# A change to a kernel

A Trainium2 kernel in Tile. Each change is traced through the code before it is run; then its result is given, and at the end why.

## The inputs

The reference program's inputs, by name, type and shape:

~~~text
x: float32 [32, 64, 256]
cond_1024: float32 [32, 256]
L0_cond_W: float32 [256, 512]
L0_cond_b: float32 [256]
L0_cond_alpha: float32 [256]
L0_ffn_W_A: float32 [8, 64, 256]
L0_ffn_W_B: float32 [8, 512, 64]
L0_ffn_W_up: float32 [8, 512, 256]
L0_ffn_W_down: float32 [8, 256, 512]
L1_cond_Wx: float32 [256, 256]
L1_cond_Wh: float32 [256, 256]
L1_cond_b: float32 [256]
L1_ffn_w1: float32 [1024, 256]
L1_ffn_w2: float32 [256, 1024]
~~~

## The kernel

This version passes the check below.

~~~python
from contextlib import ExitStack
import concourse.bass as bass
import concourse.tile as tile
from concourse import mybir
from concourse._compat import with_exitstack
from concourse.masks import make_identity
F32 = mybir.dt.float32
BF = mybir.dt.bfloat16
I32 = mybir.dt.int32
U32 = mybir.dt.uint32
AF = mybir.ActivationFunctionType
ALU = mybir.AluOpType
AX = mybir.AxisListType
PSUM = bass.MemoryType.PSUM
DRAM = bass.MemoryType.DRAM
SP = mybir.EngineType.SP
P = 128
B, T, D = 32, 64, 256
KC = D // P
TB = 256
NB = B * T // TB
NS = TB // B
TT = TB // P
E, R, F = 8, 64, 512
FC = F // P
NTT = NB * TT
ZR = TB + P
REG = B * T + P
NT = (2 * B * T - E) // P + E
DONE = [max(0, 2 * TB // P * (k + 1) - E + 1) for k in range(NB - 1)] + [NT]
NS_T = NT - 2 * B * T // P
ROWS = E * REG + NS_T * P
RW = D + 2
YROWS = 2 * B * T
G = 4
GW = P // G
WBC = F // 2
WAC = KC * P
STEP = 1.6
AHEAD = 3
WB = AHEAD + 2
XB = AHEAD + 4
HID = 1024
HC = HID // P
EPS = 1e-5
MAGIC = 1.5 * 2.0**23
@with_exitstack
def two_layer_kernel(
    ctx: ExitStack,
    tc: tile.TileContext,
    x_tok: bass.AP,
    x_t: bass.AP,
    cond_t: bass.AP,
    w_c: bass.AP,
    b_c: bass.AP,
    alpha: bass.AP,
    w_a: bass.AP,
    w_b: bass.AP,
    w_up: bass.AP,
    w_dn: bass.AP,
    w_x: bass.AP,
    w_h: bass.AP,
    b_h: bass.AP,
    w1: bass.AP,
    w2: bass.AP,
    out: bass.AP,
):
    nc = tc.nc
    const = ctx.enter_context(tc.tile_pool(name="const", bufs=1))
    keep = ctx.enter_context(tc.tile_pool(name="keep", bufs=1))
    blk = ctx.enter_context(tc.tile_pool(name="blk", bufs=3))
    work = ctx.enter_context(tc.tile_pool(name="work", bufs=3))
    small = ctx.enter_context(tc.tile_pool(name="small", bufs=4))
    wts_p = ctx.enter_context(tc.tile_pool(name="wts_p", bufs=WB))
    dram = ctx.enter_context(tc.tile_pool(name="dram", bufs=1, space=DRAM))
    ps_s = ctx.enter_context(tc.tile_pool(name="ps_s", bufs=2, space=PSUM))
    ps_g = ctx.enter_context(tc.tile_pool(name="ps_g", bufs=1, space=PSUM))
    ps_u = ctx.enter_context(tc.tile_pool(name="ps_u", bufs=1, space=PSUM))
    ps_m = ctx.enter_context(tc.tile_pool(name="ps_m", bufs=3, space=PSUM))
    def load(ap, tag, eng=None):
        t = const.tile(list(ap.shape), F32, tag=tag, name=tag)
        (eng or nc.sync).dma_start(out=t, in_=ap)
        return t
    def load_bias(ap, tag):
        t = const.tile([3 * 32, D], F32, tag=tag, name=tag)
        nc.vector.memset(t, 0.0)
        for i in range(3):
            nc.scalar.dma_start(out=t[32 * i : 32 * i + 1, :], in_=ap)
        return t
    xT = {}
    def load_xT(k):
        xT[k] = blk.tile([P, KC, TB], F32, tag="xT", name=f"xT{k}")
        nc.sync.dma_start(out=xT[k], in_=x_t[:, k])
    bc3 = load_bias(b_c, "bc")
    condT = load(cond_t, "condT", nc.scalar)
    al = load(alpha, "al", nc.scalar)
    bh_f = load_bias(b_h, "bh")
    wc = const.tile([P, 2 * KC, D], F32, tag="wc", name="wc")
    nc.sync.dma_start(out=wc[:, KC : 2 * KC], in_=w_c[:, KC : 2 * KC])
    load_xT(0)
    nc.sync.dma_start(out=wc[:, 0:KC], in_=w_c[:, 0:KC])
    def split3(t, tag):
        out3 = const.tile([3 * 32, D], BF, tag=f"{tag}3", name=f"{tag}3")
        part = small.tile([3 * 32, D], BF, tag="part3", name="part3", bufs=1)
        for i in range(3):
            rows = slice(32 * i, 32 * (i + 1))
            nc.vector.tensor_copy(part, t)
            nc.vector.tensor_copy(out3[rows, :], part[rows, :])
            if i < 2:
                nc.vector.tensor_tensor(t, t, part, ALU.subtract)
        return out3
    ones3 = const.tile([3 * 32, TB], BF, tag="ones3", name="ones3")
    nc.vector.memset(ones3, 1.0)
    bc3 = split3(bc3, "bc")
    leak1 = const.tile([P, KC], F32, tag="leak1", name="leak1")
    nc.vector.tensor_scalar(leak1, al, -1.0, 1.0, ALU.mult, ALU.add)
    leak = const.tile([P, KC, B], F32, tag="leak", name="leak")
    nc.vector.tensor_copy(leak, leak1.unsqueeze(2).to_broadcast([P, KC, B]))
    load_xT(1)
    wa = load(w_a, "wa")
    wx, wh, w1f, bh3 = [None] * 4
    ident = const.tile([P, P], F32, tag="ident", name="ident")
    make_identity(nc, ident)
    ident_b = const.tile([P, P], BF, tag="identb", name="ident_b")
    nc.vector.tensor_copy(ident_b, ident)
    ones = const.tile([P, TB], F32, tag="ones", name="ones")
    nc.gpsimd.memset(ones, 1.0)
    ones_b = const.tile([P, P], BF, tag="onesb", name="ones_b")
    nc.gpsimd.memset(ones_b, 1.0)
    before_f = const.tile([P, P], F32, tag="before_f", name="before_f")
    nc.gpsimd.affine_select(
        out=before_f, in_=ones[:, 0:P], pattern=[[1, P]], compare_op=ALU.is_gt,
        fill=0.0, base=0, channel_multiplier=-1,
    )
    before = const.tile([P, P], BF, tag="before", name="before")
    nc.vector.tensor_copy(before, before_f)
    half = const.tile([P, TT, 2], F32, tag="half", name="half")
    nc.gpsimd.memset(half, 0.5)
    eid = const.tile([P, E], F32, tag="eid", name="eid")
    ebase = const.tile([P, E], F32, tag="ebase", name="ebase")
    tno = const.tile([1, NT], F32, tag="tno", name="tno")
    tnoP = const.tile([1, NT], F32, tag="tnoP", name="tnoP")
    given = keep.tile([1, E], F32, tag="given", name="given")
    base = keep.tile([1, E + 1], F32, tag="base", name="base")
    cum = keep.tile([1, E + 1], F32, tag="cum", name="cum")
    htok = keep.tile([P, NTT, 2, RW], F32, tag="htok", name="htok")
    zrow = keep.tile([P, RW], F32, tag="zrow", name="zrow")
    def more_constants():
        nc.gpsimd.iota(eid, [[1, E]], channel_multiplier=0, allow_small_or_imprecise_dtypes=True)
        nc.gpsimd.iota(ebase, [[REG, E]], channel_multiplier=0, allow_small_or_imprecise_dtypes=True)
        nc.gpsimd.iota(tno, [[1, NT]], channel_multiplier=0, allow_small_or_imprecise_dtypes=True)
        nc.gpsimd.iota(tnoP, [[P, NT]], channel_multiplier=0, allow_small_or_imprecise_dtypes=True)
        nc.gpsimd.memset(given, 0.0)
        nc.gpsimd.iota(
            base, [[REG, E + 1]], channel_multiplier=0, allow_small_or_imprecise_dtypes=True
        )
        nc.gpsimd.memset(cum, 0.0)
        nc.gpsimd.iota(
            htok[:, :, :, D].bitcast(I32), [[P, NTT], [B * T, 2]], channel_multiplier=1
        )
        nc.gpsimd.memset(zrow, 0.0)
        nc.gpsimd.iota(
            zrow[:, D : D + 1].bitcast(I32), [[0, 1]], base=YROWS, channel_multiplier=0
        )
    magic = const.tile([P, 1], F32, tag="magic", name="magic")
    nc.gpsimd.memset(magic, MAGIC)
    xg_rows = dram.tile([ROWS, RW], F32, tag="xg_rows", name="xg_rows")
    yd_rows = dram.tile([YROWS, D], F32, tag="yd_rows", name="yd_rows")
    w_ab = dram.tile([E, P, WBC + WAC], F32, tag="w_ab", name="w_ab")
    spare = []
    def rest():
        nonlocal wx, wh, w1f, bh3
        more_constants()
        spare.append(
            nc.sync.dma_start(
                out=xg_rows[E * REG :, :].rearrange("(i p) d -> p i d", p=P),
                in_=zrow.unsqueeze(1).to_broadcast([P, NS_T, RW]),
            )
        )
        for par in range(2):
            for h in range(2):
                nc.sync.dma_start(
                    out=w_ab[par::2, h * R : (h + 1) * R, 0:WBC].rearrange("q r f -> r q f"),
                    in_=w_b[par * R : (par + 1) * R, :, h * WBC : (h + 1) * WBC],
                )
        for kc in range(KC):
            for h in range(2):
                c0 = WBC + kc * P + h * R
                nc.sync.dma_start(
                    out=w_ab[:, :, c0 : c0 + R].rearrange("e p r -> p e r"),
                    in_=wa[:, kc, :].rearrange("p (e r) -> p e r", e=E),
                )
        wx = load(w_x, "wx")
        wh = load(w_h, "wh")
        bh3 = split3(bh_f, "bh")
        w1f = load(w1, "wf")
    hs, hs2 = {}, {}
    def prefill(pst, w, w0, bias3, src):
        for c in range(KC):
            cols = slice(c * P, (c + 1) * P)
            nc.tensor.matmul(
                pst[:, c, :], bias3[:, cols], ones3,
                start=(c == 0), stop=False, skip_group_check=True,
            )
            for kc in range(KC):
                nc.tensor.matmul(
                    pst[:, c, :], w[:, w0 + kc, cols], src[:, kc, :],
                    start=False, stop=(kc == KC - 1), skip_group_check=True,
                )
                yield 0.55
    def recur(pst, w, hp, t):
        s = slice(t * B, (t + 1) * B)
        for c in range(KC):
            for kc in range(KC):
                for j in range(G):
                    f = c * P + j * GW
                    nc.tensor.matmul(
                        pst[j * GW : (j + 1) * GW, c, s], w[:, kc, f : f + GW], hp[:, kc, :],
                        start=False, stop=(kc == KC - 1), skip_group_check=True,
                    )
    ps1 = {}
    def pre1(k):
        ps1[k] = ps_s.tile([P, KC, TB], F32, tag="s1", name=f"s1_{k}")
        yield from prefill(ps1[k], wc, KC, bc3, xT[k])
    def pre1_first():
        ps1[0] = ps_s.tile([P, KC, TB], F32, tag="s1", name="s1_0")
        for a, b in ((0, 1), (1, 3), (3, NS)):
            s = slice(a * B, b * B)
            for c in range(KC):
                cols = slice(c * P, (c + 1) * P)
                nc.tensor.matmul(
                    ps1[0][:, c, s], bc3[:, cols], ones3[:, s],
                    start=(c == 0 and a == 0), stop=False, skip_group_check=True,
                )
                for kc in range(KC):
                    nc.tensor.matmul(
                        ps1[0][:, c, s], wc[:, KC + kc, cols], xT[0][:, kc, s],
                        start=False, stop=(kc == KC - 1), skip_group_check=True,
                    )
            yield 1.5
    def step1(k, t):
        if t == 0:
            hs[k] = blk.tile([P, KC, TB], F32, tag="hs", name=f"hs{k}")
        s = slice(t * B, (t + 1) * B)
        if t:
            hp = hs[k][:, :, (t - 1) * B : t * B]
        else:
            hp = hs[k - 1][:, :, TB - B : TB] if k else condT
        v = small.tile([P, KC, B], F32, tag="v", name="v")
        nc.vector.tensor_tensor(v, hp, leak, ALU.mult)
        recur(ps1[k], wc, hp, t)
        g = small.tile([P, KC, B], F32, tag="g", name="g")
        nc.scalar.activation(g, ps1[k][:, :, s], AF.Sigmoid)
        gz = small.tile([P, KC, B], F32, tag="gz", name="gz")
        nc.vector.tensor_tensor(gz, g, xT[k][:, :, s], ALU.mult)
        pre = small.tile([P, KC, B], F32, tag="pre", name="pre")
        nc.vector.tensor_tensor(pre, gz, v, ALU.add)
        nc.scalar.activation(hs[k][:, :, s], pre, AF.Tanh)
    taken = keep.tile([P, E], BF, tag="taken", name="taken")
    nc.gpsimd.memset(taken, 0.0)
    scatters, fetches, zeros = [], [], []
    def route(k):
        sc = small.tile([P, TT, E], F32, tag="sc", name="sc")
        for tt in range(TT):
            cols = slice(tt * P, (tt + 1) * P)
            pg = ps_m.tile([P, E * R], F32, tag="m", name="pg")
            for kc in range(KC):
                nc.tensor.matmul(
                    pg, hs[k][:, kc, cols], wa[:, kc, :],
                    start=(kc == 0), stop=(kc == KC - 1),
                )
                if kc == 0:
                    yield 0.9
            sq = work.tile([P, E, R], F32, tag="sq", name="sq", bufs=2)
            nc.scalar.activation(sq, pg.rearrange("p (e r) -> p e r", e=E), AF.Square)
            nc.vector.tensor_reduce(sc[:, tt, :], sq, AX.X, ALU.add)
            yield 0.9
        top = small.tile([P, TT, E], F32, tag="top", name="top")
        best = small.tile([P, TT, E], U32, tag="best", name="best")
        for tt in range(TT):
            nc.vector.max(top[:, tt, :], sc[:, tt, :])
            nc.vector.max_index(best[:, tt, :], top[:, tt, :], sc[:, tt, :])
        root = small.tile([P, TT, 2], F32, tag="root", name="root")
        nc.gpsimd.tensor_tensor(root, top[:, :, 0:2], half, ALU.pow)
        dif = small.tile([P, TT, 2], F32, tag="dif", name="dif")
        for i in range(2):
            nc.gpsimd.tensor_tensor(dif[:, :, i], root[:, :, i], root[:, :, 1 - i], ALU.subtract)
        bestf = small.tile([P, TT * 2], F32, tag="bestf", name="bestf")
        nc.vector.tensor_copy(bestf.rearrange("p (t i) -> p t i", t=TT), best[:, :, 0:2])
        sel = small.tile([P, TT * 2, E], F32, tag="sel", name="sel")
        nc.vector.tensor_tensor(
            sel, eid.unsqueeze(1).to_broadcast([P, TT * 2, E]),
            bestf.unsqueeze(2).to_broadcast([P, TT * 2, E]), ALU.is_equal,
        )
        both = small.tile([P, TT, E], BF, tag="both", name="both")
        sel4 = sel.rearrange("p (t i) e -> p t i e", t=TT)
        nc.vector.tensor_tensor(both, sel4[:, :, 0, :], sel4[:, :, 1, :], ALU.add)
        for tt in range(TT):
            cols = slice(tt * P, (tt + 1) * P)
            pt = ps_m.tile([P, D], F32, tag="m", name="pth")
            for c in range(KC):
                nc.tensor.transpose(pt[:, c * P : (c + 1) * P], hs[k][:, c, cols], ident)
            nc.scalar.activation(
                htok[:, k * TT + tt, :, 0:D], pt.unsqueeze(1).to_broadcast([P, 2, D]), AF.Copy
            )
            yield 0.8
        pr = ps_m.tile([P, TT, E], F32, tag="m", name="prk")
        for tt in range(TT):
            nc.tensor.matmul(pr[:, tt, :], ones_b, taken, start=True, stop=False)
            for u in range(tt):
                nc.tensor.matmul(pr[:, tt, :], ones_b, both[:, u, :], start=False, stop=False)
            nc.tensor.matmul(pr[:, tt, :], before, both[:, tt, :], start=False, stop=True)
        for tt in range(TT):
            nc.vector.tensor_tensor(taken, taken, both[:, tt, :], ALU.add)
        row = small.tile([P, TT, E], F32, tag="row", name="row")
        nc.vector.tensor_tensor(row, pr, ebase.unsqueeze(1).to_broadcast([P, TT, E]), ALU.add)
        mine = small.tile([P, TT * 2, E], F32, tag="mine", name="mine")
        mine4 = mine.rearrange("p (t i) e -> p t i e", t=TT)
        for i in range(2):
            nc.vector.tensor_tensor(mine4[:, :, i, :], sel4[:, :, i, :], row, ALU.mult)
        slot = small.tile([P, TT * 2], I32, tag="slot", name="slot")
        slot_f = small.tile([P, TT * 2], F32, tag="slot_f", name="slot_f")
        nc.vector.tensor_reduce(slot_f, mine, AX.X, ALU.add)
        nc.vector.tensor_copy(slot, slot_f)
        nc.scalar.activation(htok[:, k * TT : (k + 1) * TT, :, D + 1], dif, AF.Sigmoid)
        yield 0.8
        for tt in range(TT):
            for i in range(2):
                j = tt * 2 + i
                scatter(k, htok[:, k * TT + tt, i, :], slot[:, j : j + 1])
        yield 0.1
    def scatter(k, rows, slot):
        s = nc.gpsimd.indirect_dma_start(
            out=xg_rows[:, :],
            out_offset=bass.IndirectOffsetOnAxis(ap=slot, axis=0),
            in_=rows, in_offset=None, bounds_check=E * REG - 1, oob_is_err=True,
        )
        for _, other in scatters + [(k, z) for z in spare]:
            tc.declare_no_dep(s.ins, other.ins, reason="rows of their own")
        for k0, other in fetches:
            if k0 < k:
                tc.declare_no_dep(s.ins, other.ins, reason="tiles that were full before")
        scatters.append((k, s))
    tables, first, ready = {}, [], [0]
    def make_table(k):
        m = DONE[k] - ready[0]
        if not m:
            return
        pc = ps_m.tile([P, E], F32, tag="m", name="pc")
        nc.tensor.matmul(pc, ones_b, taken, start=True, stop=True)
        last = k == NB - 1
        te = small.tile([1, E], F32, tag="te", name="te")
        up = 0.5 - 0.5 / P
        nc.vector.tensor_scalar(te, pc[0:1, :], 1.0 / P, up if last else -up, ALU.mult, ALU.add)
        nc.vector.tensor_scalar(te, te, MAGIC, -MAGIC, ALU.add, ALU.add)
        nc.vector.tensor_tensor(te, te, given, ALU.subtract)
        nc.vector.tensor_tensor_scan(cum[:, 1:], ones[0:1, 0:E], te, 0.0, ALU.mult, ALU.add)
        step = small.tile([1, E], F32, tag="step", name="step")
        nc.vector.tensor_tensor(step, base[:, 1:], base[:, 0:E], ALU.subtract)
        nc.vector.scalar_tensor_tensor(step, te, -float(P), step, ALU.mult, ALU.add)
        past = small.tile([1, m, E], F32, tag="past", name="past")
        nc.vector.tensor_tensor(
            past, cum[:, 1:].unsqueeze(1).to_broadcast([1, m, E]),
            tno[:, 0:m].unsqueeze(2).to_broadcast([1, m, E]), ALU.is_le,
        )
        tab = small.tile([1, 2, m], F32, tag="tab", name="tab")
        nc.vector.tensor_reduce(tab[:, 0, :], past, AX.X, ALU.add)
        nc.vector.tensor_tensor(past, past, step.unsqueeze(1).to_broadcast([1, m, E]), ALU.mult)
        nc.vector.tensor_reduce(tab[:, 1, :], past, AX.X, ALU.add)
        nc.vector.scalar_tensor_tensor(
            tab[:, 1, :], tnoP[:, 0:m], base[:, 0:1], tab[:, 1, :], ALU.add, ALU.add
        )
        nc.vector.tensor_scalar(tab[:, 0, :], tab[:, 0, :], float(E - 1), None, ALU.min)
        tables[k] = keep.tile([1, 2, m], I32, tag=f"table{k}", name=f"table{k}")
        nc.vector.tensor_copy(tables[k], tab)
        if k == NB - 2:
            zslot = small.tile([1, E], I32, tag="zslot", name="zslot", bufs=1)
            nc.vector.tensor_tensor(zslot, pc[0:1, :], ebase[0:1, :], ALU.add)
            zeros.extend(range(E))
            zeros.append(zslot)
        if not last:
            nc.vector.tensor_scalar(cum, cum, float(m), None, ALU.min)
            used = small.tile([1, E], F32, tag="used", name="used")
            nc.vector.tensor_tensor(used, cum[:, 1:], cum[:, 0:E], ALU.subtract)
            nc.vector.tensor_tensor(given, given, used, ALU.add)
            nc.vector.scalar_tensor_tensor(
                base[:, 0:E], used, float(P), base[:, 0:E], ALU.mult, ALU.add
            )
        first.extend((k, j) for j in range(m))
        ready[0] = DONE[k]
    behind = []
    def write_zeros(n):
        for _ in range(min(n, len(zeros) - 1)):
            e = zeros.pop(0)
            r_e = nc.values_load(
                zeros[-1][0:1, e : e + 1], [SP], min_val=e * REG, max_val=e * REG + B * T - TB,
                skip_runtime_bounds_check_because="a count of at most the tokens before",
            )
            z = nc.sync.dma_start(
                out=xg_rows[bass.ds(r_e, ZR), :].rearrange("(q p) d -> p q d", p=P),
                in_=zrow.unsqueeze(1).to_broadcast([P, ZR // P, RW]),
            )
            for other in [x for _, x in scatters + fetches] + behind + spare:
                tc.declare_no_dep(z.ins, other.ins, reason="rows nobody had so far")
            behind.append(z)
    wab, wue, wde, xg, xgT, ghT, aT, ys = {}, {}, {}, {}, {}, {}, {}, {}
    def t_load(i):
        k, j = first[i]
        e_i = nc.values_load(
            tables[k][0:1, 0, j : j + 1], [SP], min_val=0, max_val=E - 1,
            skip_runtime_bounds_check_because="held to E - 1 when the table is made",
        )
        r_i = nc.values_load(
            tables[k][0:1, 1, j : j + 1], [SP], min_val=0, max_val=ROWS - P,
            skip_runtime_bounds_check_because="tiles start in a region or in the spare one",
        )
        xg[i] = wts_p.tile([P, RW], F32, tag="xg", name=f"xg{i}", bufs=XB)
        f = nc.sync.dma_start(out=xg[i], in_=xg_rows[bass.ds(r_i, P), :])
        for k0, other in scatters:
            if k0 > k:
                tc.declare_no_dep(f.ins, other.ins, reason="a tile that was full before")
        if k < NB - 1:
            for other in behind + spare:
                tc.declare_no_dep(f.ins, other.ins, reason="a tile that was full before")
        fetches.append((k, f))
        wab[i] = wts_p.tile([P, WBC + WAC], F32, tag="wab", name=f"wab{i}")
        nc.sync.dma_start(out=wab[i], in_=w_ab[bass.ds(e_i, 1)].rearrange("o p c -> (o p) c"))
        wue[i] = wts_p.tile([P, KC, F], F32, tag="wue", name=f"wue{i}")
        nc.sync.dma_start(out=wue[i], in_=w_up[:, bass.ds(e_i, 1)].rearrange("p o k f -> p (o k) f"))
        wde[i] = wts_p.tile([P, FC, D], F32, tag="wde", name=f"wde{i}")
        nc.sync.dma_start(out=wde[i], in_=w_dn[:, bass.ds(e_i, 1)].rearrange("p o c d -> p (o c) d"))
    def t_turn(i):
        pt = ps_m.tile([P, KC, P], F32, tag="m", name="ptx")
        for c in range(KC):
            nc.tensor.transpose(pt[:, c, :], xg[i][:, c * P : (c + 1) * P], ident)
        xgT[i] = work.tile([P, KC, P], F32, tag="xgT", name=f"xgT{i}")
        nc.vector.tensor_copy(xgT[i], pt)
    def t_gh(i):
        pt = ps_m.tile([P, P], F32, tag="m", name="pgh")
        for kc in range(KC):
            nc.tensor.matmul(
                pt, wab[i][:, WBC + kc * P : WBC + (kc + 1) * P], xgT[i][:, kc, :],
                start=(kc == 0), stop=(kc == KC - 1),
            )
        ghT[i] = work.tile([P, P], F32, tag="ghT", name=f"ghT{i}")
        nc.vector.tensor_copy(ghT[i], pt)
    sls, stores = {}, []
    def t_g(i):
        g = ps_g.tile([P, 2, F], F32, tag="g", name="g")
        for j in range(FC // 2):
            for h in range(2):
                rows = slice(h * R, (h + 1) * R)
                nc.tensor.matmul(
                    g[:, h, j * P : (j + 1) * P],
                    wab[i][rows, j * P : (j + 1) * P], ghT[i][rows, :],
                    start=True, stop=True,
                )
        gv = g[:, :, 0 : 2 * P]
        sg = work.tile([P, 2, 2 * P], F32, tag="sg", name="sg", bufs=2)
        nc.scalar.activation(sg, gv, AF.Sigmoid)
        sls[i] = work.tile([P, 2, 2 * P], F32, tag="sl", name="sl", bufs=2)
        nc.vector.tensor_tensor(sls[i], sg, gv, ALU.mult)
    def t_up(i):
        u = ps_u.tile([P, FC, P], F32, tag="u", name="u")
        for f in range(FC):
            for kc in range(KC):
                nc.tensor.matmul(
                    u[:, f, :], wue[i][:, kc, f * P : (f + 1) * P], xgT[i][:, kc, :],
                    start=(kc == 0), stop=(kc == KC - 1),
                )
            if f == 1:
                yield
        aT[i] = work.tile([P, FC, P], F32, tag="a", name=f"a{i}", bufs=2)
        nc.vector.tensor_tensor(
            aT[i], sls[i].rearrange("p h (j c) -> p (h j) c", c=P), u, ALU.mult
        )
    def t_down(i):
        y = ps_m.tile([P, D], F32, tag="m", name="y")
        for f in range(FC):
            nc.tensor.matmul(
                y, aT[i][:, f, :], wde[i][:, f, :],
                start=(f == 0), stop=(f == FC - 1),
            )
            if f == 1:
                yield
        ys[i] = work.tile([P, D], F32, tag="ys", name=f"ys{i}")
        nc.scalar.activation(ys[i], y, AF.Identity, scale=xg[i][:, D + 1 : D + 2])
        s = nc.gpsimd.indirect_dma_start(
            out=yd_rows[:, :],
            out_offset=bass.IndirectOffsetOnAxis(ap=xg[i][:, D : D + 1].bitcast(I32), axis=0),
            in_=ys[i][:, :], in_offset=None, bounds_check=YROWS - 1, oob_is_err=False,
        )
        for other in stores:
            tc.declare_no_dep(s.ins, other.ins, reason="rows of their own, or read by nobody")
        stores.append(s)
    def tiles():
        loaded = 0
        for j in range(-2, NT + 1):
            while ready[0] < min(j + 3, NT):
                yield None
            while loaded < min(j + 1 + AHEAD, ready[0]):
                t_load(loaded)
                loaded += 1
            if 0 <= j < NT:
                t_g(j)
                yield 0.7
                for _ in t_up(j):
                    yield 0.9
                yield 0.9
            if 0 <= j + 1 < NT:
                t_gh(j + 1)
            if j + 2 < NT:
                t_turn(j + 2)
            yield 0.9
            if 0 <= j - 1:
                for _ in t_down(j - 1):
                    yield 0.9
                yield 0.9
    acc, yk = {}, {}
    def fetch(k):
        acc[k] = wts_p.tile([P, TT, D], F32, tag="wab", name=f"acc{k}")
        nc.sync.dma_start(out=acc[k], in_=x_tok[:, k])
        yk[k] = wts_p.tile([P, 2, TT, D], F32, tag="wde", name=f"yk{k}")
        for i in range(2):
            r0 = i * B * T + k * TB
            nc.sync.dma_start(
                out=yk[k][:, i], in_=yd_rows[r0 : r0 + TB, :].rearrange("(t p) d -> p t d", p=P)
            )
    def combine(k):
        for i in range(2):
            nc.vector.tensor_tensor(acc[k], acc[k], yk[k][:, i], ALU.add)
    ps2 = {}
    xn, pre2 = {}, {}
    def x_turn(k):
        xn[k] = work.tile([P, KC, TB], F32, tag="xn", name="xn", bufs=2)
        pt = ps_m.tile([P, KC, TB], F32, tag="m", name="pt")
        for c in range(KC):
            for tt in range(TT):
                nc.tensor.transpose(
                    pt[:, c, tt * P : (tt + 1) * P], acc[k][:, tt, c * P : (c + 1) * P], ident
                )
        nc.scalar.activation(xn[k], pt, AF.Copy)
    def x_mm(k, i):
        if i == 0:
            ps2[k] = ps_s.tile([P, KC, TB], F32, tag="s1", name=f"s2_{k}")
            pre2[k] = prefill(ps2[k], wx, 0, bh3, xn[k])
        next(pre2[k], None)
    def step2(k, t):
        if t == 0:
            hs2[k] = blk.tile([P, KC, TB], F32, tag="hs", name=f"hs2_{k}")
        s = slice(t * B, (t + 1) * B)
        if t:
            hp = hs2[k][:, :, (t - 1) * B : t * B]
        else:
            hp = hs2[k - 1][:, :, TB - B : TB] if k else condT
        recur(ps2[k], wh, hp, t)
        nc.scalar.activation(hs2[k][:, :, s], ps2[k][:, :, s], AF.Tanh)
    wq, ws_ = {}, {}
    def quant_w(name, src):
        if src is None:
            src = load(w2.rearrange("p (k a) d -> p k (a d)", k=KC), "wf", nc.gpsimd)
            yield
            yield
        n1, n2 = src.shape[1], src.shape[2]
        part = small.tile([P, 1], F32, tag="part", name="part")
        nc.vector.tensor_reduce(part, src, AX.XY, ALU.add, apply_absolute_value=True)
        pm = ps_m.tile([P, 1], F32, tag="m", name="pm")
        nc.tensor.matmul(pm, ones[:, 0:P], part, start=True, stop=True)
        s = const.tile([P, 1], F32, tag=f"s_{name}", name=f"s_{name}")
        nc.vector.tensor_scalar(s, pm, 1.0 / (P * n1 * n2), EPS, ALU.mult, ALU.max)
        inv = small.tile([P, 1], F32, tag="inv", name="inv")
        nc.vector.reciprocal(inv, s)
        q = const.tile([P, n1, n2], BF, tag=f"q_{name}", name=f"q_{name}")
        wq[name] = q if name == "w1" else q.rearrange("p k (a d) -> p (k a) d", d=D)
        ws_[name] = s
        yield
        nc.vector.tensor_scalar(src, src, inv, 1.0, ALU.mult, ALU.min)
        yield
        nc.vector.tensor_scalar(src, src, -1.0, MAGIC, ALU.max, ALU.add)
        yield
        nc.vector.tensor_scalar(q, src, -MAGIC, None, ALU.add)
        yield
    def scales(am, s_w, tag):
        n = am.shape[1]
        nc.vector.tensor_scalar(am, am, EPS, None, ALU.max)
        sc = small.tile([P, n], F32, tag=f"qs{tag}", name="qs")
        nc.vector.reciprocal(sc, am)
        nc.vector.tensor_scalar(sc, sc, 127.0, None, ALU.mult)
        dq = small.tile([P, n], F32, tag=f"dq{tag}", name="dq")
        nc.vector.tensor_scalar(dq, am, 1.0 / 127.0, s_w, ALU.mult, ALU.mult)
        return sc, dq
    def integers(r, src, sc, tag):
        n = src.shape[-1]
        nc.scalar.activation(r, src, AF.Identity, bias=magic, scale=sc)
        q = work.tile([P, n], BF, tag=f"q{tag}", name="q", bufs=2)
        nc.vector.tensor_scalar(q, r, -MAGIC, 127.0, ALU.add, ALU.min)
        return q
    h1, dq1, q1, q1T, q2, dq2, am2, q2T = {}, {}, {}, {}, {}, {}, {}, {}
    def a_in(k):
        ph = ps_m.tile([P, TT, D], F32, tag="m", name="ph")
        for tt in range(TT):
            for c in range(KC):
                nc.tensor.transpose(
                    ph[:, tt, c * P : (c + 1) * P], hs2[k][:, c, tt * P : (tt + 1) * P], ident
                )
        am = small.tile([P, TT], F32, tag="ama", name="am")
        nc.vector.tensor_reduce(am, ph, AX.X, ALU.max, apply_absolute_value=True)
        sc, dq1[k] = scales(am, ws_["w1"], "a")
        r = work.tile([P, TT, D], F32, tag="ra", name="r", bufs=1)
        q1[k] = [integers(r[:, tt], ph[:, tt], sc[:, tt : tt + 1], "a") for tt in range(TT)]
    def a_turn(k):
        pt = ps_m.tile([P, TT, KC, P], BF, tag="m", name="ptb")
        for tt in range(TT):
            for c in range(KC):
                nc.tensor.transpose(pt[:, tt, c, :], q1[k][tt][:, c * P : (c + 1) * P], ident_b)
        q1T[k] = work.tile([P, TT, KC, P], BF, tag="qTa", name="qT", bufs=2)
        nc.vector.tensor_scalar(q1T[k], pt, -128.0, None, ALU.max)
    def a_mm(k, tt, o):
        if o == 0:
            h1[k, tt] = wts_p.tile([P, HID], F32, tag="wue", name="h1")
            pm1[0] = ps_g.tile([P, HID // 512, 512], F32, tag="g", name="pm1")
        cols = slice(o * 512, (o + 1) * 512)
        for kc in range(KC):
            nc.tensor.matmul(
                pm1[0][:, o, :], q1T[k][:, tt, kc, :], wq["w1"][:, kc, cols],
                start=(kc == 0), stop=(kc == KC - 1),
            )
        nc.scalar.activation(
            h1[k, tt][:, cols], pm1[0][:, o, :], AF.Gelu, scale=dq1[k][:, tt : tt + 1]
        )
    pm1 = [None]
    def b_max(k, tt):
        am2[k, tt] = small.tile([P, 1], F32, tag="amb", name="am")
        nc.vector.tensor_reduce(
            am2[k, tt], h1[k, tt], AX.X, ALU.max, apply_absolute_value=True
        )
    def b_int(k, tt):
        sc, dq2[k, tt] = scales(am2[k, tt], ws_["w2"], "b")
        q2[k, tt] = integers(h1[k, tt], h1[k, tt], sc, "b")
    def b_turn(k, tt):
        pt = ps_m.tile([P, HC, P], BF, tag="m", name="ptb")
        for c in range(HC):
            nc.tensor.transpose(pt[:, c, :], q2[k, tt][:, c * P : (c + 1) * P], ident_b)
        q2T[k, tt] = work.tile([P, HC, P], BF, tag="qTb", name="qT", bufs=2)
        nc.vector.tensor_scalar(q2T[k, tt], pt, -128.0, None, ALU.max)
    def b_mm(k, tt):
        po = ps_u.tile([P, D], F32, tag="u", name="po")
        for c in range(HC):
            nc.tensor.matmul(
                po, q2T[k, tt][:, c, :], wq["w2"][:, c, :],
                start=(c == 0), stop=(c == HC - 1),
            )
        o = work.tile([P, D], F32, tag="o", name="o")
        nc.vector.scalar_tensor_tensor(o, po, dq2[k, tt], acc[k][:, tt, :], ALU.mult, ALU.add)
        r0 = k * TB + tt * P
        nc.sync.dma_start(out=out[r0 : r0 + P, :], in_=o)
    def run(*gens):
        for g in gens:
            for _ in g:
                pass
    def pull(g, cost):
        while cost > 0:
            c = next(g, None)
            if c is None:
                break
            cost -= c
        return cost
    tile_s = tiles()
    first_pre = pre1_first()
    next(first_pre)
    for k in range(NB + 1):
        if k + 2 < NB:
            load_xT(k + 2)
        routing = route(k - 1) if k else None
        ahead = pre1(k + 1) if k + 1 < NB else iter(())
        t = 0
        while t < NS if k < NB else routing:
            left = STEP
            if k < NB:
                step1(k, t)
            next(first_pre, None)
            if k == 0 and t == 1:
                rest()
            if routing:
                left = pull(routing, 0.8)
                if left > 0:
                    make_table(k - 1)
                    routing = None
                left += STEP - 0.8
            write_zeros(2)
            if t % 2:
                left -= 0.5 - pull(ahead, 0.5)
            pull(tile_s, left)
            t += 1
        if routing:
            run(routing)
            make_table(k - 1)
        if k == NB - 1:
            write_zeros(E)
    def slowly(*gens):
        for g in gens:
            for _ in g:
                for _ in range(8):
                    yield
    quants = slowly(quant_w("w1", w1f), quant_w("w2", None))
    for _ in tile_s:
        next(quants, None)
    run(quants)
    BESIDE = [
        [(b_int, -2, 1), (a_in, -1)],
        [(b_turn, -2, 0), (x_turn, 1)],
        [(a_turn, -1), (b_mm, -2, 0)],
        [(a_mm, -1, 0, 0), (b_turn, -2, 1), (x_mm, 1, 0)],
        [(a_mm, -1, 0, 1), (x_mm, 1, 1)],
        [(a_mm, -1, 1, 0), (b_mm, -2, 1), (b_max, -1, 0)],
        [(a_mm, -1, 1, 1), (x_mm, 1, 2), (b_int, -1, 0)],
        [(x_mm, 1, 3), (b_max, -1, 1), (combine, 2)],
    ]
    fetch(0)
    fetch(1)
    combine(0)
    x_turn(0)
    for i in range(2 * KC):
        x_mm(0, i)
    combine(1)
    for k in range(NB + 2):
        if k + 2 < NB:
            fetch(k + 2)
        for t in range(NS):
            if k < NB:
                step2(k, t)
            for what, off, *rest in BESIDE[t]:
                if 0 <= k + off < NB:
                    what(k + off, *rest)
def _layouts(i):
    def split(a, n):
        return a.reshape(n, P, *a.shape[1:]).swapaxes(0, 1)
    xs = i["x"].transpose(1, 0, 2).reshape(B * T, D)
    return {
        "x_tok": xs.reshape(NB, TT, P, D).transpose(2, 0, 1, 3),
        "x_t": xs.reshape(NB, TB, KC, P).transpose(3, 0, 2, 1),
        "cond_t": split(i["cond_1024"].T, KC),
        "w_c": split(i["L0_cond_W"].T, 2 * KC),
        "b_c": i["L0_cond_b"].reshape(1, D),
        "alpha": i["L0_cond_alpha"].reshape(KC, P).T,
        "w_a": split(i["L0_ffn_W_A"].reshape(E * R, D).T, KC),
        "w_b": i["L0_ffn_W_B"].reshape(E // 2, 2, F, R).transpose(1, 3, 0, 2).reshape(P, E // 2, F),
        "w_up": i["L0_ffn_W_up"].reshape(E, F, KC, P).transpose(3, 0, 2, 1),
        "w_dn": i["L0_ffn_W_down"].reshape(E, D, FC, P).transpose(3, 0, 2, 1),
        "w_x": split(i["L1_cond_Wx"], KC),
        "w_h": split(i["L1_cond_Wh"], KC),
        "b_h": i["L1_cond_b"].reshape(1, D),
        "w1": split(i["L1_ffn_w1"].T, KC),
        "w2": split(i["L1_ffn_w2"].T, HC),
    }
def kernel(**inputs):
    import numpy as _np
    import concourse.bacc as _bacc
    import concourse.tile as _tile
    from concourse.bass_utils import run_bass_kernel_spmd as _run
    nc = _bacc.Bacc("TRN2", target_bir_lowering=False, num_devices=1)
    arrays, args = {}, []
    for name, a in _layouts({k: _np.asarray(v) for k, v in inputs.items()}).items():
        a = _np.ascontiguousarray(a)
        arrays[f"in_{name}_dram"] = a
        args.append(nc.dram_tensor(f"in_{name}_dram", a.shape, F32, kind="ExternalInput").ap())
    args.append(nc.dram_tensor("out_dram", (B * T, D), F32, kind="ExternalOutput").ap())
    with _tile.TileContext(nc) as tc:
        two_layer_kernel(tc, *args)
    r = _run(nc, [arrays], core_ids=[0])
    got = r.results[0]["out_dram"]
    return _np.ascontiguousarray(got.reshape(T, B, D).transpose(1, 0, 2))
~~~

## The check

Each version is built for the chip and then run in the instruction-level simulator with its race detector on. The run must end, and the outputs must be finite and agree with the reference within bounds. A version can fail by a data race, a semaphore race, a deadlock, NaN or inf, wrong values, a read of memory that it has not written, or a refusal by the build. The simulator fills memory that was never written with NaN and refuses most reads of bytes that still belong to an earlier tile. Tile gives a tile its slot at its first write; tiles of one tag take their slots in the order in which the code first writes them, while other ready work may be reordered; a deadlock over slots is found when the kernel is built.

## Change 1, to the kernel above

~~~diff
--- before.py
+++ after.py
@@ -1,4 +1,5 @@
 from contextlib import ExitStack
+from itertools import chain
 import concourse.bass as bass
 import concourse.tile as tile
 from concourse import mybir
@@ -37,6 +38,8 @@
 WBC = F // 2
 WAC = KC * P
 STEP = 1.6
+WARM = 0.22
+SPARSE = 3
 AHEAD = 3
 WB = AHEAD + 2
 XB = AHEAD + 4
@@ -91,6 +94,11 @@
     def load_xT(k):
         xT[k] = blk.tile([P, KC, TB], F32, tag="xT", name=f"xT{k}")
         nc.sync.dma_start(out=xT[k], in_=x_t[:, k])
+    warm_in = const.tile([P, 512], BF, tag="warm_in", name="warm_in")
+    nc.vector.memset(warm_in, 0.0)
+    one_row = const.tile([1, B], F32, tag="one_row", name="one_row")
+    nc.vector.memset(one_row, 1.0)
+    bc1 = load(b_c, "bc1", nc.scalar)
     bc3 = load_bias(b_c, "bc")
     condT = load(cond_t, "condT", nc.scalar)
     al = load(alpha, "al", nc.scalar)
@@ -214,10 +222,16 @@
             for kc in range(KC):
                 for j in range(G):
                     f = c * P + j * GW
-                    nc.tensor.matmul(
+                    last = nc.tensor.matmul(
                         pst[j * GW : (j + 1) * GW, c, s], w[:, kc, f : f + GW], hp[:, kc, :],
                         start=False, stop=(kc == KC - 1), skip_group_check=True,
                     )
+        return last.ins
+    def warm(us):
+        if us > 0.1:
+            idle = ps_m.tile([P, 512], F32, tag="m", name="idle")
+            for _ in range(max(1, round(us / WARM))):
+                nc.tensor.matmul(idle, warm_in[:, 0:P], warm_in, start=True, stop=True)
     ps1 = {}
     def pre1(k):
         ps1[k] = ps_s.tile([P, KC, TB], F32, tag="s1", name=f"s1_{k}")
@@ -229,7 +243,8 @@
             for c in range(KC):
                 cols = slice(c * P, (c + 1) * P)
                 nc.tensor.matmul(
-                    ps1[0][:, c, s], bc3[:, cols], ones3[:, s],
+                    ps1[0][:, c, s],
+                    bc3[:, cols] if a else bc1[:, cols], ones3[:, s] if a else one_row,
                     start=(c == 0 and a == 0), stop=False, skip_group_check=True,
                 )
                 for kc in range(KC):
@@ -248,7 +263,7 @@
             hp = hs[k - 1][:, :, TB - B : TB] if k else condT
         v = small.tile([P, KC, B], F32, tag="v", name="v")
         nc.vector.tensor_tensor(v, hp, leak, ALU.mult)
-        recur(ps1[k], wc, hp, t)
+        last = recur(ps1[k], wc, hp, t)
         g = small.tile([P, KC, B], F32, tag="g", name="g")
         nc.scalar.activation(g, ps1[k][:, :, s], AF.Sigmoid)
         gz = small.tile([P, KC, B], F32, tag="gz", name="gz")
@@ -256,30 +271,41 @@
         pre = small.tile([P, KC, B], F32, tag="pre", name="pre")
         nc.vector.tensor_tensor(pre, gz, v, ALU.add)
         nc.scalar.activation(hs[k][:, :, s], pre, AF.Tanh)
+        return last
     taken = keep.tile([P, E], BF, tag="taken", name="taken")
     nc.gpsimd.memset(taken, 0.0)
     scatters, fetches, zeros = [], [], []
-    def route(k):
-        sc = small.tile([P, TT, E], F32, tag="sc", name="sc")
-        for tt in range(TT):
-            cols = slice(tt * P, (tt + 1) * P)
-            pg = ps_m.tile([P, E * R], F32, tag="m", name="pg")
-            for kc in range(KC):
-                nc.tensor.matmul(
-                    pg, hs[k][:, kc, cols], wa[:, kc, :],
-                    start=(kc == 0), stop=(kc == KC - 1),
-                )
-                if kc == 0:
-                    yield 0.9
-            sq = work.tile([P, E, R], F32, tag="sq", name="sq", bufs=2)
-            nc.scalar.activation(sq, pg.rearrange("p (e r) -> p e r", e=E), AF.Square)
-            nc.vector.tensor_reduce(sc[:, tt, :], sq, AX.X, ALU.add)
-            yield 0.9
+    sc = {}
+    def score(k, tt):
+        if tt == 0:
+            sc[k] = small.tile([P, TT, E], F32, tag="sc", name="sc")
+        cols = slice(tt * P, (tt + 1) * P)
+        pg = ps_m.tile([P, E * R], F32, tag="m", name="pg")
+        for kc in range(KC):
+            nc.tensor.matmul(
+                pg, hs[k][:, kc, cols], wa[:, kc, :],
+                start=(kc == 0), stop=(kc == KC - 1),
+            )
+            if kc == 0:
+                yield 0.9
+        sq = work.tile([P, E, R], F32, tag="sq", name="sq", bufs=2)
+        nc.scalar.activation(sq, pg.rearrange("p (e r) -> p e r", e=E), AF.Square)
+        nc.vector.tensor_reduce(sc[k][:, tt, :], sq, AX.X, ALU.add)
+        yield 0.9
+    def turn_rows(k, tt):
+        pt = ps_m.tile([P, D], F32, tag="m", name="pth")
+        cols = slice(tt * P, (tt + 1) * P)
+        for c in range(KC):
+            nc.tensor.transpose(pt[:, c * P : (c + 1) * P], hs[k][:, c, cols], ident)
+        nc.scalar.activation(
+            htok[:, k * TT + tt, :, 0:D], pt.unsqueeze(1).to_broadcast([P, 2, D]), AF.Copy
+        )
+    def place(k):
         top = small.tile([P, TT, E], F32, tag="top", name="top")
         best = small.tile([P, TT, E], U32, tag="best", name="best")
         for tt in range(TT):
-            nc.vector.max(top[:, tt, :], sc[:, tt, :])
-            nc.vector.max_index(best[:, tt, :], top[:, tt, :], sc[:, tt, :])
+            nc.vector.max(top[:, tt, :], sc[k][:, tt, :])
+            nc.vector.max_index(best[:, tt, :], top[:, tt, :], sc[k][:, tt, :])
         root = small.tile([P, TT, 2], F32, tag="root", name="root")
         nc.gpsimd.tensor_tensor(root, top[:, :, 0:2], half, ALU.pow)
         dif = small.tile([P, TT, 2], F32, tag="dif", name="dif")
@@ -296,13 +322,7 @@
         sel4 = sel.rearrange("p (t i) e -> p t i e", t=TT)
         nc.vector.tensor_tensor(both, sel4[:, :, 0, :], sel4[:, :, 1, :], ALU.add)
         for tt in range(TT):
-            cols = slice(tt * P, (tt + 1) * P)
-            pt = ps_m.tile([P, D], F32, tag="m", name="pth")
-            for c in range(KC):
-                nc.tensor.transpose(pt[:, c * P : (c + 1) * P], hs[k][:, c, cols], ident)
-            nc.scalar.activation(
-                htok[:, k * TT + tt, :, 0:D], pt.unsqueeze(1).to_broadcast([P, 2, D]), AF.Copy
-            )
+            turn_rows(k, tt)
             yield 0.8
         pr = ps_m.tile([P, TT, E], F32, tag="m", name="prk")
         for tt in range(TT):
@@ -329,6 +349,10 @@
                 j = tt * 2 + i
                 scatter(k, htok[:, k * TT + tt, i, :], slot[:, j : j + 1])
         yield 0.1
+    def route(k):
+        for tt in range(TT):
+            yield from score(k, tt)
+        yield from place(k)
     def scatter(k, rows, slot):
         s = nc.gpsimd.indirect_dma_start(
             out=xg_rows[:, :],
@@ -422,6 +446,13 @@
         if k < NB - 1:
             for other in behind + spare:
                 tc.declare_no_dep(f.ins, other.ins, reason="a tile that was full before")
+        for k0, other in scatters:
+            if k0 <= k:
+                tc.add_manual_dep(
+                    f.ins, other.ins.name,
+                    mybir.DependencyInfo(mybir.DependencyClass.Sync, mybir.DependencyReason.DATA),
+                    reason="its rows",
+                )
         fetches.append((k, f))
         wab[i] = wts_p.tile([P, WBC + WAC], F32, tag="wab", name=f"wab{i}")
         nc.sync.dma_start(out=wab[i], in_=w_ab[bass.ds(e_i, 1)].rearrange("o p c -> (o p) c"))
@@ -667,20 +698,42 @@
         return cost
     tile_s = tiles()
     first_pre = pre1_first()
+    warm(3.4)
     next(first_pre)
-    for k in range(NB + 1):
+    early = {}
+    for k in range(SPARSE):
+        load_xT(k + 2)
+        early[k] = score(k, 0)
+        late = score(k - 1, 1) if k else iter(())
+        placing = place(k - 1) if k else iter(())
+        ahead = pre1(k + 1)
+        work_of = [[late], [late], [placing], [placing, ahead], [ahead, placing],
+                   [early[k], placing], [early[k]], [ahead, ahead]]
+        if k == 0:
+            work_of = [[first_pre], [first_pre], [ahead], [ahead], [ahead],
+                       [early[0]], [early[0]], [ahead]]
+        for t in range(NS):
+            last = step1(k, t)
+            with tc.issue_after(last):
+                left = 1.1 - sum(next(g, 0.0) for g in work_of[t])
+                warm(left)
+            if k == 0 and t == 1:
+                rest()
+        run(early[k], late, placing, ahead)
+        if k:
+            make_table(k - 1)
+    for k in range(SPARSE, NB + 1):
         if k + 2 < NB:
             load_xT(k + 2)
-        routing = route(k - 1) if k else None
+        routing = route(k - 1)
+        if k == SPARSE:
+            routing = chain(score(k - 1, 1), place(k - 1))
         ahead = pre1(k + 1) if k + 1 < NB else iter(())
         t = 0
         while t < NS if k < NB else routing:
             left = STEP
             if k < NB:
                 step1(k, t)
-            next(first_pre, None)
-            if k == 0 and t == 1:
-                rest()
             if routing:
                 left = pull(routing, 0.8)
                 if left > 0:
~~~

### Trace

**Step 1. Inventory, in diff order.**
- Import of `chain`; constants `WARM = 0.22` and `SPARSE = 3`.
- New const tiles: `warm_in` [128, 512] BF (1 KiB), `one_row` [1, 32] F32, `bc1` [1, 256] F32 from `b_c`.
- `recur` returns the last matmul's `.ins`. `warm(us)` writes an `idle` tile in `ps_m`, tag "m".
- `pre1_first`: for `a == 0` the bias matmul takes `bc1` and `one_row`.
- `step1` returns `last`.
- `route` is cut into `score`, `turn_rows` and `place`; `sc` becomes a dict of tiles, tag "sc".
- `t_load` gains manual dependencies from `scatters` with `k0 <= k`.
- Driver: `warm(3.4)`, a hand-written schedule for blocks 0 to 2 under `tc.issue_after(last)`, then the old loop from 3.

**Step 2. Space and tags.** Growth is 2 KiB plus 128 B per partition. The large parts are about 35 KiB const, 35 keep, 12 blk, 44 work, 57 wts_p and about 10 small, near 193 KiB against roughly 208. Tag "bc1" meets neither "bc" nor "bc3". PSUM has 2 (`ps_s`) + 2 (`ps_g`, two banks) + 1 + 3 = 8 banks, and `idle` is 512 fp32 = 2 KiB, one bank of the existing three. Nothing overflows.

**Step 3. The new bias matmul.** The stationary operand `bc1[:, cols]` is [1, 128] F32, the moving `one_row` is [1, 32] F32, and the output `ps1[0][:, c, 0:32]` is 128 × 32. K is 1 on both sides, both start at partition 0 and both are F32. The value is b × 1.0, the same bias that the three bf16 parts sum to. `one_row` is filled by `nc.vector.memset(one_row, 1.0)` and `bc1` by its DMA, both before use.

Do the accumulate bits still work? `start=(c == 0 and a == 0)` gives one clear of the bank over all four quadrants, since M is 128. With c=1 the bits are clear, so that bias overwrites; the `wc` matmuls then add. Parts a=1 and a=3 use fresh columns, whose bits are clear. The K=1 matmul and the K=128 ones both need row group 0, so they are not disjoint row tiles writing one bank. The seed is correct.

**Step 4. Block 0 by hand.** `next(first_pre)` fills step 0. At t=0, `step1(0,0)` is traced, then part (1,3). At t=1, step 1 runs on a filled slice, then part (3,8) is written. Steps 2 to 7 are covered. `ahead = pre1(1)` has four yields, taken at t=2, 3, 4, 7. `early[0]` is taken at t=5 and 6: it reads `hs[0][:, kc, 0:128]`, steps 0 to 3, already traced. `rest()` still comes at t=1, before `place(0)` reads `eid` or `ebase`, and before `turn_rows` writes `htok`.

**Step 5. Block 1, a middle trip.** `late = score(0, 1)` reads hs[0] columns 128:256, complete after block 0. Its two nexts at t=0 and 1 finish both the square and the reduce into `sc[0]`. `placing` begins at t=2 and reads `sc[0][:, 0]` and `[:, 1]`, both written. Its four yields fall at t=2 (rows 0), 3 (rows 1), 4 (ranks and slots), 5 (scatters). `ahead` is taken at 3, 4, 7, 7: four matmul sets. `run(...)` only closes the generators. `sc[1]` is made at t=5 beside `sc[0]`, two of four slots.

**Step 6. Slots of "m" with a group left open.** `score` yields between kc=0 and kc=1. Could three later tiles be first written in between and wait on pg? At k=1: t=0 writes pg, left = 0.2, `round(0.2/0.22)` = 1, so one `idle`; t=1 finishes pg before its own `idle`. At t=5, pg opens, the scatters take no PSUM, left is negative or about 0.1, at most one `idle` follows, and t=6 finishes pg. At k=1 at most one tile stands between, and three slots exist. The open group keeps its own bank, so an `idle` matmul with `start=True` clears nothing of it. No cycle.

**Step 7. `idle` with no reader.** Its matmuls write it in order on TensorE; its release depends on those accessors, and the next user of the slot follows it. `warm_in` is zeroed before, so no NaN is streamed. The prologue gives `round(3.4/0.22)` = 15 matmuls.

**Step 8. `issue_after(last)`.** It adds NoSync edges from TensorE work in the block to the last recurrence matmul of step t. Does that matmul need anything within the block? It needs `ps1[k]`, filled earlier, and `hp` from step t-1. All edges point backwards in trace order. NoSync edges do not replace data waits, which come from access tracking.

**Step 9. Ring tiles.** `load_xT(2..4)` occur in blocks 0 to 2, and 5 at k=3; xT[3] takes xT[0]'s slot after block 0's reads. hs[3] takes hs[0]'s slot, whose last readers are `score(0,1)`, `place(0)` and step 0 of block 1, all traced earlier. ps1[2] takes ps1[0]'s slot in block 1 after block 0's sigmoids. All releases precede the new writes.

**Step 10. Tables and hand-over.** `make_table(0)` has DONE[0] = 0 and returns; `make_table(1)` makes m = 1 with `taken` holding blocks 0 and 1 only. At k=3 `chain(score(2,1), place(2))` follows the finished `early[2]`, giving `sc[2]` both halves; `make_table(2)` has m = 4. `zeros` fills only at k=6, so skipping `write_zeros` early drops nothing. `tile_s` is merely delayed; its first requirement is `ready >= 1`. At k=NB, `routing` is a generator and truthy as before.

**Step 11. Manual dependencies.** For a fetch of table k, scatters with `k0 > k` keep `declare_no_dep`; those with `k0 <= k` now get a Sync edge. The sets are disjoint. With f as the dependent, as the argument order of `declare_no_dep(f.ins, other.ins)` also has it, every target was traced before f, so no cycle forms. A reversed meaning would close a cycle, yet the call form puts the instruction object first and the other by name, which fits "f waits on that name". This matches the requirement in the Trainium skill's DMA page that a DMA reading what another wrote waits for its full completion semaphore.

**Step 12. Names.** `sc` in `a_in` and `b_int` is assigned locally, so the dict is not disturbed; `make_table` has its own `last`.

**Step 13. Weighing.** No fault was found. The riskiest new access is the fetch of `xg_rows` beside newly timed scatters, closed by the `if k0 <= k` edge; next is the open `pg` among `idle` tiles, closed by the yield count in step 6. The remaining doubt is how the builder takes the manual edge and the unread tile. The forecast is a pass.

Verdict before the run: it passes the check (chance of passing: 83 in 100).

### Result

The version passed the check. It also gave the right result on a Trainium2 chip.

## Why change 1 passed

A near version failed with a data race:

~~~text
RaceCondition: Single-core race (core 0)
READ(xg_rows_160) without proper synchronization with prior op WRITE(xg_rows_160) that updates DMASW4_49 to 48, but this READ only waited on DMASW4_49 >= 32. Both are SDMA packets (numbered per (queue, engine) ring, over the whole run, in the order their producers registered them): prior is packet #20 on SWDGE queue 0 (qPoolDynamic) engine 0; current is packets on HWDGE queue of SP (qSPDynamicHW) engines 0,1,2,3,4,5,6,7,8,9,10,11,12,13,14,15 (#59 on engine 0): different DMA queues, and nothing but a waited semaphore orders packets across queues. Remedy: wait the earlier DMA's semaphore before  [cut]
[cut]
~~~

From that version to this one:

~~~diff
--- before.py
+++ after.py
@@ -447,4 +447,11 @@
             for other in behind + spare:
                 tc.declare_no_dep(f.ins, other.ins, reason="a tile that was full before")
+        for k0, other in scatters:
+            if k0 <= k:
+                tc.add_manual_dep(
+                    f.ins, other.ins.name,
+                    mybir.DependencyInfo(mybir.DependencyClass.Sync, mybir.DependencyReason.DATA),
+                    reason="its rows",
+                )
         fetches.append((k, f))
         wab[i] = wts_p.tile([P, WBC + WAC], F32, tag="wab", name=f"wab{i}")
~~~

The weak place is `f = nc.sync.dma_start(out=xg[i], in_=xg_rows[bass.ds(r_i, P), :])`. It reads at a register-held offset rows that `indirect_dma_start` scatters from the Pool queue. Scatters are declared independent of one another, and of fetches with `k0 < k`; fetches drop only scatters with `k0 > k`. A fetch must therefore still wait for every scatter with `k0 <= k`.

The near version left that to Tile's own tracking. Its message shows an SP read of `xg_rows` waiting for `DMASW4_49 >= 32`, while the prior Pool write raises it to 48: one 16-count completion short. Only scatters write `xg_rows` from Pool, so the pair is a scatter and a tile fetch; which ones is not named. The added loop gives `f` a `DependencyClass.Sync` edge to each scatter with `k0 <= k`, and the race is gone.

The deciding rule is in the message and the Trainium skill's DMA page: only a waited, full completion semaphore orders such DMAs. Why tracking lost the edge is not printed; the web of `declare_no_dep` calls is a likely source. The earlier passing kernel had no such edge. No printed line names its protection; likely its schedule or neighbouring waits covered the pair.

The trace in hindsight. The forecast was right. Steps 11 and 13 decided it: they named the `xg_rows` fetch beside the scatters as riskiest and closed it with the `if k0 <= k` edge. Step 11 did not ask whether Tile would have kept that order unaided; the near version shows it did not. The recounts agree: 2176 B of growth, 15 prologue matmuls, four yields of `place`, m = 1 and then 4. Step 11 left the direction of `add_manual_dep` partly to its call form. The clean build and the vanished race settle that, and the build also took the unread `idle` tile.

To carry over. When scatters and fetches of one DRAM tensor are rescheduled under many `declare_no_dep` exemptions, list for each fetch the scatters it truly needs and check that each has an ordering edge of its own, since the tracked one can fall a completion short.
